# A change to a kernel

A Trainium2 kernel in raw Bass. Each change is traced through the code before it is run; then its result is given, and at the end why.

## The inputs

The reference program's inputs, by name, type and shape:

~~~text
L0_attn_hidden_states: float32 [8, 512, 128]
L0_attn_Wq: float32 [128, 128]
L0_attn_Wk: float32 [128, 128]
L0_attn_Wv: float32 [128, 128]
L0_attn_Wlr: float32 [32, 128]
L0_attn_Wg: float32 [128, 128]
L0_attn_Wo: float32 [128, 128]
L0_attn_cq: float32 [128, 4]
L0_attn_ck: float32 [128, 4]
L0_attn_cv: float32 [128, 4]
L0_attn_W_in_init: float32 [1, 4, 16, 8]
L0_attn_W_out_init: float32 [1, 4, 16, 8]
L0_attn_ln_g: float32 [8]
L0_attn_ln_b: float32 [8]
L0_ffn_W_router: float32 [8, 128]
L0_ffn_W_gate: float32 [8, 512, 128]
L0_ffn_W_up: float32 [8, 512, 128]
L0_ffn_W_down: float32 [8, 128, 512]
L1_attn_in_proj_w: float32 [128, 512]
L1_attn_conv_w: float32 [256, 1, 4]
L1_attn_conv_b: float32 [256]
L1_attn_x_proj_w: float32 [256, 96]
L1_attn_dt_proj_w: float32 [64, 256]
L1_attn_dt_proj_b: float32 [256]
L1_attn_A_log: float32 [256, 16]
L1_attn_D_param: float32 [256]
L1_attn_out_proj_w: float32 [256, 128]
L1_ffn_gate_w: float32 [128, 8]
L1_ffn_gate_b: float32 [8]
L1_ffn_w1: float32 [8, 128, 512]
L1_ffn_b1: float32 [8, 512]
L1_ffn_w2: float32 [8, 512, 128]
L1_ffn_b2: float32 [8, 128]
~~~

## The kernel

This version passes the check below. Parts that the changes do not touch are left out, as marked.

~~~python
from contextlib import ExitStack
import concourse.bass as bass
from concourse import mybir
F32 = mybir.dt.float32
BF16 = mybir.dt.bfloat16
I32 = mybir.dt.int32
U32 = mybir.dt.uint32
ALU = mybir.AluOpType
ACT = mybir.ActivationFunctionType
AX_X = mybir.AxisListType.X
P = 128
B, L, D = 8, 512, 128
T = B * L
NT = T // P
G4 = NT // 4
H, HD, DI, CH = 16, 8, 4, 16
NCH = L // CH
E = 8
F = 512
FC = F // P
CONV = 4
TILES_A = 2 * T // P + E
CAP = int(1.25 * T / E)
CT = CAP // P
DIN, NS, DTR = 256, 16, 64
XD = DTR + 2 * NS
GD = DIN // P
TPS = 3
# ... lines 29 to 34 stand in the diff
    a = ap.unsqueeze(axis)
    shape = list(a.shape)
    shape[axis] = n
    return a.broadcast_to(shape)
def flat(a):
    return a if len(a.shape) == 2 else a.rearrange("p a b -> p (a b)") if len(a.shape) == 3 else a.rearrange("p a b c -> p (a b c)")
class Region:
    def __init__(self, tile):
        self.cols, self.at = flat(tile), 0
    def take(self, *shape):
        n = 1
        for s in shape:
            n *= s
        a = self.cols[:, self.at:self.at + n]
        self.at += n
        assert self.at <= self.cols.shape[1]
        if len(shape) == 2:
            a = a.rearrange("p (a b) -> p a b", a=shape[0])
        if len(shape) == 3:
            a = a.rearrange("p (a b c) -> p a b c", a=shape[0], b=shape[1])
        return a
class Order:
    def __init__(self, eng, sem):
        self.eng, self.sem, self.base, self.n = eng, sem, 0, 0
    def mark(self, ins):
        self.n += 1
        ins.then_inc(self.sem, 1)
        return self.n
    def wait(self, n=None):
        n = self.n if n is None else n
        v = self.base + n
        self.eng.wait_ge(self.sem, v)
    def link(self, ins):
        self.mark(ins)
        self.wait()
# ... lines 70 to 76 left out
def build(nc, d):
    with ExitStack() as ctx:
        def sb(name, shape, dt=F32):
            return ctx.enter_context(nc.sbuf_tensor(name, shape, dt))
        def sem(name):
            return ctx.enter_context(nc.semaphore(name))
        def dram(name, shape):
# ... lines 84 to 90 stand in the diff
        slots_y1 = dram("slots_y1", [E * CAP, D])
        bc_scr = dram("bc_scr", [2 * 2 * NS, L])
        ps = ctx.enter_context(nc.psum_tensor("ps", [P, 8, 512], F32))
        ident = sb("ident", [P, P])
        upper = sb("upper", [P, P])
        ones = sb("ones", [P, P])
# ... lines 97 to 100 left out
        xn = sb("xn", [P, NT, D])
        xnT = sb("xnT", [P, T])
        stats = sb("stats", [P, NT, 6])
        mv = sb("mv", [P, NT, 2])
        rstd = sb("rstd", [P, NT])
        wproj = sb("wproj", [P, 4 * P])
        wlr = sb("wlr", [P, 2 * H])
        wo = sb("wo", [P, D])
        taps = sb("taps", [P, 3, CONV])
        ln_gb = sb("ln_gb", [P, 2])
        wrt = sb("wrt", [P, E])
        wg_a = sb("wg_a", [P, E * F])
        wu_a = sb("wu_a", [P, E * F])
        wd_a = sb("wd_a", [P, E * FC * D])
        cv = sb("cv", [P, 4, L])
        gateT = sb("gateT", [P, T])
        K = sb("K", [P, HD, L])
        V = sb("V", [P, HD, L])
        Q = sb("Q", [P, HD, L])
        O = sb("O", [P, HD, L])
        nrm = sb("nrm", [P, 2, L])
# ... lines 122 to 132 left out
        tl = sb("tl", [P, 3, E])
# ... lines 134 to 145 stand in the diff
        r = Region(xn[:])
        th, hid = r.take(TPS, F), r.take(TPS, F)
# ... lines 148 to 155 left out
        EK, EQ = r.take(DI, CH), r.take(DI, CH)
        VV = r.take(2, HD * CH)
# ... lines 158 to 163 stand in the diff
        WI, WO = sb("WI", [P, 2, DI * HD]), sb("WO", [P, 2, DI * HD])
        MK, MQ, ZK, ZQ = (sb(n, [P, CH]) for n in ("MK", "MQ", "ZK", "ZQ"))
# ... lines 166 to 171 left out
        a_neg, w_rt1, b_rt1, b_e1, b_e2 = r.take(GD, NS), r.take(E), r.take(E), r.take(E, FC), r.take(E)
# ... lines 173 to 201 left out
        x_loaded = sem("x_loaded")
# ... lines 203 to 209 left out
        ln_var = sem("ln_var")
        ln_std = sem("ln_std")
        xn_ready = sem("xn_ready")
        xnT_ps = sem("xnT_ps")
        xnT_copied = sem("xnT_copied")
# ... lines 215 to 231 left out
        logits_ps = sem("logits_ps")
        logits_ready = sem("logits_ready")
        probs_ready = sem("probs_ready")
        mask_ready = sem("mask_ready")
        ranks_ps = sem("ranks_ps")
        slots_ready = sem("slots_ready")
# ... lines 238 to 241 left out
        rec_k = sem("rec_k")
# ... lines 243 to 252 left out
        o_ps = sem("o_ps")
        o_copied = sem("o_copied")
# ... lines 255 to 261 left out
        hidT_copied = sem("hidT_copied")
# ... lines 263 to 279 stand in the diff
        out_stored = sem("out_stored")
        w1_loaded = sem("w1_loaded")
# ... lines 282 to 322 left out
        N_W1 = 13
# ... lines 324 to 367 left out
        def _(sp):
# ... lines 369 to 403 left out
            for k in range(TPS):
                sp.wait_ge(xg_used, k + 1)
                sp.dma_start(xg[:, k, :], slots_x[(TPS + k) * P:(TPS + k + 1) * P, :]).then_inc(xg_loaded[k], 16)
            with sp.Fori(1, ROUTED_STEPS - 1) as c:
                for k in range(TPS):
                    sp.wait_ge(xg_used, c * TPS + (k + 1))
                    sp.dma_start(xg[:, k, :], slots_x[bass.ds((c + 1) * (TPS * P) + k * P, P), :]).then_inc(xg_loaded[k], 16)
                    sp.wait_ge(y_copied, c * TPS + (k + 2 - TPS))
                    sp.dma_start(slots_y[bass.ds((c - 1) * (TPS * P) + k * P, P), :], yg[:, k, :]).then_inc(y_stored[k], 16)
# ... lines 413 to 428 stand in the diff
                             (flat(a_neg), "a_log"), (w_rt1, "w_rt1"), (b_rt1, "b_rt1"), (flat(b_e1), "b_e1"),
# ... lines 430 to 435 stand in the diff
                sp.dma_start(xg1[k], slots_x1[bass.ds(e * CAP, CAP), :].rearrange("(i p) c -> p i c", p=P)).then_inc(e1_loaded[k], 16)
# ... lines 437 to 442 left out
            def b_load(c, q):
# ... lines 444 to 447 left out
                at = NS * (c % 2) + q
                sp.dma_start(b_rows[:, 2 * (q % 2):2 * (q % 2) + 2, :].rearrange("p n t -> p (n t)"),
                             pair[at:at + 1, :].partition_broadcast(P).rearrange("p o t -> p (o t)")).then_inc(b_loaded[q % 2], 16)
            def c_load(c, q):
# ... lines 452 to 456 left out
                at = NS // 2 * (c % 2) + NS // 4 + q
# ... lines 458 to 496 left out
        def _(pool):
# ... lines 498 to 532 left out
            def q_product(c):
                pool.wait_ge(p3_ready, c)
                pool.wait_ge(q_ps, c)
                pq_of(pool, c).then_inc(pq_ready, 1)
            def o_product(c):
                pool.wait_ge(qh_ready, c + 1)
                pool.wait_ge(o_ps, c + 1)
                op_of(pool).then_inc(op_ready, 1)
            q_product(FIRST)
            with pool.Fori(FIRST, AFTER - 1) as c:
# ... lines 543 to 564 stand in the diff
                for j in range(2):
# ... lines 566 to 616 left out
                                                ).then_inc(y1_gathered[g], 16)
# ... lines 618 to 643 stand in the diff
                pe.wait_ge(xnT_copied, b + 1)
# ... lines 645 to 649 left out
                if b >= 1:
                    pe.wait_ge(gate_copied, b)
# ... lines 652 to 658 stand in the diff
                pe.wait_ge(xg_loaded[k], c * 16 - (FIRST - 1) * 16)
                since(pe, y_copied, c * TPS - FIRST * TPS + (k - 2))
                pe.transpose(ps[:, 0, 0:P], xg[:, k, :], ident[:]).then_inc(xg_used, 1)
# ... lines 662 to 694 left out
            def step(c, here, before=False, after=False):
                if here:
                    xg_T(c, 2)
                if before:
                    hid_T(c - 1, 2)
                q_sums(c, 0, 4)
                if before:
                    down(c - 1, 2)
                if here:
                    up(c, 2)
                q_sums(c, 4, HD)
                for k in range(2):
                    if after:
                        xg_T(c + 1, k)
                    if here:
                        hid_T(c, k)
                        down(c, k)
                    if after:
                        up(c + 1, k)
                    if k == 0:
                        o_sums(c)
            with pe.Fori(0, FIRST - 1) as c:
                step(c, False)
            step(FIRST - 1, False, after=True)
            step(FIRST, True, after=True)
# ... lines 720 to 741 stand in the diff
                if p == 0:
                    pe.wait_ge(e1_loaded[k], 48 * (e // 2 + 1))
                since(pe, moe_out, q)
                bank = ps[:, 7, :]
# ... lines 746 to 748 left out
                elif p < 10:
                    f, half = divmod(p - 2, 2)
                    m = pe.matmul(bank[:, 0:CAP // 2], w_e1[k][:, f * P:(f + 1) * P],
                                  xgT1[:, half * (CAP // 2):(half + 1) * (CAP // 2)], start=True, stop=True)
                elif p < 12:
                    half = p - 10
# ... lines 755 to 761 left out
            def inner(r, g):
                bank = ps[:, in_bank(r, g), :]
# ... lines 764 to 848 left out
            inner(0, 1)
# ... lines 850 to 855 stand in the diff
            delta(0, 0)
# ... lines 857 to 866 left out
        def _(act):
# ... lines 868 to 881 left out
            for cu in range(NCU):
# ... lines 883 to 889 left out
                if w == 2:
                    act.wait_ge(gate_ps, b + 1)
                    act.activation(gateT[:, b * L:(b + 1) * L], ps[:, 6, :], ACT.Copy).then_inc(gate_copied, 1)
                    act.wait_ge(lr_ps, b + 1)
                    if b >= 2:
                        act.wait_ge(lr_stored[b % 2], 16 * (b // 2))
# ... lines 896 to 902 stand in the diff
                if n == 1:
                    act.wait_ge(norm2, 1)
                act.activation(TMP, t[:], ACT.Square).then_inc(squared, 1)
            for n in range(2):
                act.wait_ge(norm2, n + 1)
                act.activation(nrm[:, n, :], nrm[:, n, :], ACT.Sqrt).then_inc(norm_root, 1)
# ... lines 909 to 920 left out
            def hT(c, k):
                act.wait_ge(hidT_ps, c * TPS - (FIRST * TPS - k - 1))
                act.activation(hidT[:, k, :], ps[:, 1 + 2 * k, :], ACT.Copy).then_inc(hidT_copied, 1)
            def y(c, k):
                act.wait_ge(y_ps, c * TPS - (FIRST * TPS - k - 1))
                act.wait_ge(y_stored[k], c * 16 - (FIRST - 1) * 16)
                act.activation(yg[:, k, :], ps[:, 0, 0:D], ACT.Copy).then_inc(y_copied, 1)
            def o_copy(c):
                act.wait_ge(o_ps, c + 2)
# ... lines 930 to 936 stand in the diff
                if start:
                    exp(E3[:, DI:2 * DI, :], rec_3, exp_3, temper)
                else:
                    exp(E3, rec_3, exp_3, temper)
                exp(EK, rec_k, exp_k)
                if not start:
                    o_copy(c - 1)
                if before:
                    y(c - 1, 1)
                if here:
                    xT(c, 2)
                if before:
                    hT(c - 1, 2)
                if not last:
                    act.activation(VC, packed(V, c, 1), ACT.Copy).then_inc(v_packed, 1)
                    act.activation(KK, packed(K, c, 2), ACT.Copy).then_inc(k_packed, 1)
                if before:
                    y(c - 1, 2)
                if here:
                    act.preload_act_table(ACT.Silu)
# ... lines 957 to 962 stand in the diff
                    xT(c + 1, 0)
                exp(EQ, rec_q, exp_q)
                if here:
                    hT(c, 0)
                if not last:
                    act.activation(VV.rearrange("p j (e l) -> p e j l", e=HD),
                                   V[:, :, bass.ds(c * CH, 2 * CH)].rearrange("p e (j l) -> p e j l", j=2), ACT.Copy).then_inc(v_pair, 1)
                if here:
                    y(c, 0)
                if after:
# ... lines 973 to 978 stand in the diff
            step(FIRST - 1, False, after=True)
            step(FIRST, True, after=True)
# ... lines 981 to 1011 stand in the diff
                bank = ps[:, 7, :]
# ... lines 1013 to 1015 left out
                elif p < 10:
                    f, half = divmod(p - 2, 2)
                    i = act.activation(hid1[:, f, half * (CAP // 2):(half + 1) * (CAP // 2)], bank[:, 0:CAP // 2], ACT.Relu,
                                       bias=b_e1[:, e, f:f + 1])
                elif p < 12:
                    half = p - 10
                    i = act.activation(yT1[:, half * (CAP // 2):(half + 1) * (CAP // 2)], bank[:, 0:CAP // 2], ACT.Identity,
                                       bias=b_e2[:, e:e + 1])
# ... lines 1024 to 1115 left out
            def scale(g):
# ... lines 1117 to 1124 left out
            for k, g in enumerate(LAST_ORDER):
                if k + 2 < G4:
                    scale(LAST_ORDER[k + 2])
                act.wait_ge(mix_ready, G4 + k + 1)
                v = flat(y1_first)[:, g * 512:(g + 1) * 512]
                act.activation(v, v, ACT.Silu).then_inc(mix_silu, 1)
        @block.vector
# ... lines 1132 to 1138 stand in the diff
                for i in range(NT):
# ... lines 1140 to 1151 stand in the diff
                else:
                    o.link(tt(lg, lgf, bc(b_rt1, 1, NT), ALU.add))
                o.link(dve.tensor_reduce(lmx[:], lg, AX_X, ALU.max))
                tt(lg, lg, bc(lmx[:], 2, E), ALU.subtract).then_inc(logits_ready, 1)
                dve.wait_ge(probs_ready, layer + 1)
# ... lines 1157 to 1169 left out
                for j in range(2):
                    o.mark(tt(w12[:, j, :], top[:, :, j], wsum[:], ALU.mult))
                    o.mark(tt(oh[:, j], bc(iota_e[:], 1, NT), bc(e12[:, j, :], 2, E), ALU.is_equal))
# ... lines 1173 to 1183 stand in the diff
                    o.link(dve.tensor_copy(tl_i[:], tl[:, 0, :]))
# ... lines 1185 to 1206 left out
                o.wait()
# ... lines 1208 to 1211 left out
                o.link(dve.tensor_scalar(kept[:], kept[:], -float(SKIP), float(SKIP), ALU.mult, ALU.add))
# ... lines 1213 to 1219 stand in the diff
                w, s = cu % 3, cu % 4
# ... lines 1221 to 1258 left out
            o.wait()
            o.mark(tt(PP[:, 0:DI], rows(K[:, :, 0:CH]), fast(WI[:, 1, :]), ALU.mult))
            o.wait()
            o.link(red(SK, PP[:, 0:DI], AX_X, ALU.add))
            o.mark(red(MK[:], over_D(SK), AX_X, ALU.max))
            o.mark(red(M3[:, DI:2 * DI], SK, AX_X, ALU.max))
# ... lines 1265 to 1271 stand in the diff
                n0 = c * TPS - FIRST * TPS
                def gated(k):
                    if not routed:
                        return
                    dve.wait_ge(gate_silu, n0 + (k + 1))
# ... lines 1277 to 1283 stand in the diff
                z_3 = o.mark(red(Z3[:, j:], E3[:, j:], AX_X, ALU.add))
                if first:
# ... lines 1286 to 1301 left out
                o.wait(l_k)
                h_k = o.mark(tt(EK, EK, bc(ZK[:], 1, DI), ALU.mult))
                o.wait(n_3)
                if first:
                    w_c = o.mark(dve.tensor_copy(SC[:, :, 0], X[:, DI * HD:2 * DI * HD]))
                else:
# ... lines 1308 to 1313 stand in the diff
                def q_softmax():
                    dve.wait_ge(q_ps, c + 1)
                    m_q = o.mark(red(MQ[:], ps[:, 7, 0:DI * CH].rearrange("p (D l) -> p l D", D=DI), AX_X, ALU.max))
                    o.wait(m_q)
                    tt(EQ, ps[:, 7, 0:DI * CH].rearrange("p (D l) -> p D l", D=DI), bc(MQ[:], 1, DI), ALU.subtract).then_inc(rec_q, 1)
# ... lines 1319 to 1326 left out
                def o_product():
                    dve.wait_ge(qh_ready, c + 1)
                    dve.wait_ge(o_ps, c + 1)
                    op_of(dve).then_inc(op_ready, 1)
# ... lines 1331 to 1341 left out
                o.wait(p_2)
                s_2 = o.mark(red(S2, PP, AX_X, ALU.add))
                o.wait(s_2)
                m_2 = o.mark(red(M2[:], S2, AX_X, ALU.max))
                o.wait(m_2)
# ... lines 1347 to 1352 stand in the diff
                o.wait(z_2)
                r_2 = o.mark(dve.reciprocal(Z2[:], Z2[:]))
# ... lines 1355 to 1364 stand in the diff
                w_1 = o.mark(dve.scalar_tensor_tensor(WI[:, 0, :], GR[:, 0], lr_of(0, c), WI[:, 1, :], ALU.mult, ALU.add))
                dve.wait_ge(pq_ready, c + 1)
                o.wait(w_1)
                w_2 = o.mark(dve.scalar_tensor_tensor(WI[:, 1, :], GR[:, 1], lr_of(0, c), WI[:, 0, :], ALU.mult, ALU.add))
                dve.wait_ge(k_packed, c + 1)
                o.wait(w_2)
# ... lines 1371 to 1374 left out
                o.wait(s_3)
                m_3 = o.mark(red(M3[:], S3, AX_X, ALU.max))
                m_k = o.mark(red(MK[:], over_D(SK), AX_X, ALU.max))
                o.wait(m_k)
                tt(EK, SK, bc(MK[:], 1, DI), ALU.subtract).then_inc(rec_k, 1)
# ... lines 1380 to 1432 stand in the diff
                dve.wait_ge(y0_used, c * NS + NS)
# ... lines 1434 to 1490 left out
            last = None
            for k, g in enumerate((*LAST_ORDER, None)):
                if g is not None:
                    y1, y2 = (flat(a)[:, g * 512:(g + 1) * 512] for a in (y1_first, xnT[:]))
# ... lines 1495 to 1513 left out
    r["ln_gb"] = c(np.stack([np.tile(a["L0_attn_ln_g"], H), np.tile(a["L0_attn_ln_b"], H)], axis=1))
# ... lines 1515 to 1547 left out
~~~

## The check

Each version is built for the chip and then run in the instruction-level simulator with its race detector on. The run must end, and the outputs must be finite and agree with the reference within bounds. A version can fail by a data race, a semaphore race, a deadlock, NaN or inf, wrong values, a read of memory that it has not written, or a refusal by the build. The simulator fills memory that was never written with NaN and refuses most reads of bytes that still belong to an earlier tile.

## Change 1, to the kernel above

~~~diff
--- before.py
+++ after.py
@@ -29,6 +29,8 @@
 ROUTED_STEPS = TILES_A // TPS
 FIRST = 3
 AFTER = FIRST + ROUTED_STEPS
+SPLIT = 3 * P
+PARTS = ((0, SPLIT), (SPLIT, L))
 EPS = 1e-5
 SKIP = 1 << 20
 def bc(ap, axis, n):
@@ -84,7 +86,7 @@
             return nc.dram_tensor(name, shape, F32).ap()
         qkv_scr = dram("qkv_scr", [3, P, T])
         lr_scr = dram("lr_scr", [2 * H, T])
-        o_scr = dram("o_scr", [P, T])
+        o_scr = [dram(f"o_scr{n}", [B * H, HD * (hi - lo)]) for n, (lo, hi) in enumerate(PARTS)]
         slots_x = dram("slots_x", [TILES_A * P, D])
         slots_y = dram("slots_y", [TILES_A * P, D])
         slots_x1 = dram("slots_x1", [E * CAP, D])
@@ -134,12 +136,17 @@
         tl_i = sb("tl_i", [P, E], I32)
         texp = sb("texp", [P, TILES_A])
         texp_i = sb("texp_i", [P, TILES_A], I32)
-        r = Region(O[:])
-        lg, mask, rank, keep = (r.take(NT, E) for _ in range(4))
-        oh, prod = (r.take(2, NT, E) for _ in range(2))
-        tot, inc = (r.take(E, NT) for _ in range(2))
-        tcmp = r.take(TILES_A, E)
-        zero = r.take(4 * D)
+        class Dispatch:
+            def __init__(self, tile):
+                r = Region(tile)
+                self.lg, self.mask, self.rank, self.keep = (r.take(NT, E) for _ in range(4))
+                self.oh, self.prod = (r.take(2, NT, E) for _ in range(2))
+                self.tot, self.inc = (r.take(E, NT) for _ in range(2))
+                self.rest = r
+        route = Dispatch(O[:]), Dispatch(Q[:])
+        tcmp = route[0].rest.take(TILES_A, E)
+        zero = route[0].rest.take(4 * D)
+        logit_bank, rank_bank = (0, 1), (1, 2)
         TMP = xnT[:].rearrange("p (e t) -> p e t", e=HD)
         r = Region(xnT[:])
         xg, xgT, yg = r.take(TPS, D), r.take(TPS, P), r.take(TPS, D)
@@ -158,6 +165,22 @@
         r = Region(LZ)
         OP = r.take(DI, HD, CH)
         S2, S3, E2, E3 = (r.take(2 * DI, CH) for _ in range(4))
+        o_sq = wd_a[:, 0:HD * SPLIT].rearrange("p (e t) -> p e t", e=HD)
+        oT = (wu_a[:, E * F - B * SPLIT:E * F].rearrange("p (b t) -> p b t", b=B),
+              wd_a[:, E * F - B * (L - SPLIT):E * F].rearrange("p (b t) -> p b t", b=B))
+        gate_bt = gateT[:].rearrange("p (b t) -> p b t", b=B)
+        groups = [(k, half) for k in range(L // P) for half in range(2)]
+        group_bank = (1, 2, 3, 4, 5, 6, 0, 7)
+        def group_tiles(g):
+            k, half = groups[g]
+            return [4 * b + k for b in range(4 * half, 4 * half + 4)]
+        def by_group(a, g):
+            k, half = groups[g]
+            return a.rearrange("p (b k) c -> p k b c", k=4)[:, k, 4 * half:4 * half + 4, :]
+        def oT_of(g):
+            k, half = groups[g]
+            n, at = (0, k * P) if k < 3 else (1, 0)
+            return oT[n][:, 4 * half:4 * half + 4, at:at + P], gate_bt[:, 4 * half:4 * half + 4, k * P:(k + 1) * P]
         X = sb("X", [P, 2 * DI * HD])
         r = Region(wproj[:])
         KK, VC = r.take(2 * CH, HD), r.take(CH, HD)
@@ -263,17 +286,20 @@
         y_ps = sem("y_ps")
         y_copied = sem("y_copied")
         y_stored = [sem(f"y_stored{k}") for k in range(TPS)]
+        o_mean_ps = sem("o_mean_ps")
         o_centred = sem("o_centred")
         o_squared = sem("o_squared")
+        o_var_ps = sem("o_var_ps")
         o_var = sem("o_var")
         o_root = sem("o_root")
         o_ready = sem("o_ready")
         o_stored = sem("o_stored")
         oT_loaded = sem("oT_loaded")
+        oT_scaled = sem("oT_scaled")
         oT_ready = sem("oT_ready")
         s_ps = sem("s_ps")
         s_used = sem("s_used")
-        y_gathered = sem("y_gathered")
+        y_gathered = [sem(f"y_gathered{g}") for g in range(G4)]
         mix_ready = sem("mix_ready")
         mix_silu = sem("mix_silu")
         x1_ready = sem("x1_ready")
@@ -413,16 +439,6 @@
             for j in range((ROUTED_STEPS - 2) * TPS, ROUTED_STEPS * TPS):
                 sp.wait_ge(y_copied, j + 2)
                 sp.dma_start(slots_y[j * P:(j + 1) * P, :], yg[:, j % TPS, :]).then_inc(y_stored[j % TPS], 16)
-            sp.wait_ge(o_centred, 1)
-            for g in range(4):
-                sp.dma_start(x[:, 8 * g:8 * g + 8, :],
-                             d["x"].rearrange("(i p) c -> p i c", p=P)[:, 8 * g:8 * g + 8, :]).then_inc(x_loaded, 16)
-            sp.wait_ge(o_ready, 1)
-            for b in range(B):
-                sp.dma_start(o_scr.rearrange("(h e) (b t) -> b h e t", h=H, b=B)[b],
-                             O[b * H:(b + 1) * H, :, :]).then_inc(o_stored, 16)
-            sp.wait_ge(o_stored, 16 * B)
-            sp.dma_start(K[:].rearrange("p a b -> p (a b)"), o_scr).then_inc(oT_loaded, 16)
             sp.wait_ge(y_copied, TILES_A + 1)
             for dst, src in ((w_inp, "w_in1"), (flat(w_x1), "w_x1"), (w_dt1[0:DTR, :], "w_dt1"), (flat(w_o1), "w_o1"),
                              (flat(cw_rows), "conv_rows"), (conv_b1, "conv_b1"), (dt_b1, "dt_b1"), (d_1, "d_1"),
@@ -430,6 +446,18 @@
                              (b_e2, "b_e2")):
                 src = d[src].partition_broadcast(P).rearrange("p o e -> p (o e)") if src in ("b_rt1", "conv_rows") else d[src]
                 sp.dma_start(dst, src).then_inc(w1_loaded, 16)
+            def turn(n):
+                lo, hi = PARTS[n]
+                sp.wait_ge(o_ready, n + 1)
+                sp.dma_start(o_scr[n].rearrange("p (e t) -> p e t", e=HD), O[:, :, lo:hi]).then_inc(o_stored, 16)
+                sp.wait_ge(o_stored, 16 * (n + 1))
+                sp.dma_start(oT[n], o_scr[n].rearrange("(b h) (e t) -> (h e) b t", h=H, e=HD)).then_inc(oT_loaded, 16)
+            turn(0)
+            sp.wait_ge(o_ps, NCH + 1)
+            for g in range(4):
+                sp.dma_start(x[:, 8 * g:8 * g + 8, :],
+                             d["x"].rearrange("(i p) c -> p i c", p=P)[:, 8 * g:8 * g + 8, :]).then_inc(x_loaded, 16)
+            turn(1)
             def expert_loads(e, k):
                 sp.dma_start(w_e1[k], d["w_e1"][bass.ds(e * P, P), :]).then_inc(e1_loaded[k], 16)
                 sp.dma_start(flat(w_e2[k]), d["w_e2"][:, bass.ds(e * FC * D, FC * D)]).then_inc(e1_loaded[k], 16)
@@ -543,22 +571,24 @@
                 o_product(c)
                 q_product(c + 1)
             o_product(AFTER - 1)
+            q_product(AFTER)
             def gather(lo, hi):
                 for i in range(lo, hi):
                     for j, dst in enumerate((xn[:], xnT[:].rearrange("p (i c) -> p i c", c=D))):
                         pool.indirect_dma_start(out=dst[:, i, :], out_offset=None, in_=slots_y,
                                                 in_offset=bass.IndirectOffsetOnAxis(ap=sl_put[:, j, i:i + 1], axis=0)
-                                                ).then_inc(y_gathered, 16)
+                                                ).then_inc(y_gathered[i // 4], 16)
+            for k in range(TPS):
+                pool.wait_ge(y_stored[k], 16 * (ROUTED_STEPS + 1))
             beside = 5
-            for c in range(AFTER, NCH):
-                pool.wait_ge(rec_k, c + 1)
-                if c == AFTER:
-                    for k in range(TPS):
-                        pool.wait_ge(y_stored[k], 16 * (ROUTED_STEPS + 1))
-                gather(beside * (c - AFTER), beside * (c + 1 - AFTER))
-            gather(beside * (NCH - AFTER), NT)
-            pool.wait_ge(oT_ready, 1)
-            pool.wait_ge(y_gathered, 16 * 2 * NT)
+            for c in range(AFTER, NCH - 1):
+                gather(beside * (c - AFTER), beside * (c - AFTER) + 2)
+                o_product(c)
+                q_product(c + 1)
+                gather(beside * (c - AFTER) + 2, beside * (c + 1 - AFTER))
+            gather(beside * (NCH - 1 - AFTER), NT)
+            for g in range(G4):
+                pool.wait_ge(y_gathered[g], 16 * 8)
             pool.wait_ge(slots_ready, 2)
             pool.wait_ge(xn_ready, 2 * NT)
             for i in range(NT):
@@ -618,26 +648,23 @@
         @block.tensor
         def _(pe):
             pe.wait_ge(consts_ready, 6)
-            def transposes(layer):
-                for g in range(G4):
-                    n = layer * G4 + g
-                    if n >= 2:
-                        pe.wait_ge(xnT_copied, n - 1)
-                    for j in range(4):
-                        i = 4 * g + j
-                        pe.wait_ge(xn_ready, layer * NT + i + 1)
-                        t = pe.transpose(ps[:, g % 2, j * P:(j + 1) * P], xn[:, i, :], ident[:])
-                    t.then_inc(xnT_ps, 1)
-            def router(layer, w):
-                pe.wait_ge(xnT_copied, (layer + 1) * G4)
-                for i in range(NT):
-                    m = pe.matmul(ps[:, 0, i * E:(i + 1) * E], xnT[:, i * P:(i + 1) * P], w, start=True, stop=True)
-                m.then_inc(logits_ps, 1)
+            def logits(layer, tiles, w):
+                for i in tiles:
+                    m = pe.matmul(ps[:, logit_bank[layer], i * E:(i + 1) * E], xnT[:, i * P:(i + 1) * P], w, start=True, stop=True)
+                return m
+            def ranks(layer):
                 pe.wait_ge(mask_ready, layer + 1)
-                mk = mask.rearrange("p i e -> p (i e)")
-                pe.matmul(ps[:, 1, 0:NT * E], upper[:], mk, start=True, stop=True).then_inc(ranks_ps, 1)
-                pe.matmul(ps[:, 0, 0:NT * E], ones[:], mk, start=True, stop=True).then_inc(ranks_ps, 1)
-            transposes(0)
+                mk = route[layer].mask.rearrange("p i e -> p (i e)")
+                pe.matmul(ps[:, rank_bank[layer], 0:NT * E], upper[:], mk, start=True, stop=True).then_inc(ranks_ps, 1)
+                pe.matmul(ps[:, logit_bank[layer], 0:NT * E], ones[:], mk, start=True, stop=True).then_inc(ranks_ps, 1)
+            for g in range(G4):
+                if g >= 2:
+                    pe.wait_ge(xnT_copied, g - 1)
+                for j in range(4):
+                    i = 4 * g + j
+                    pe.wait_ge(xn_ready, i + 1)
+                    t = pe.transpose(ps[:, g % 2, j * P:(j + 1) * P], xn[:, i, :], ident[:])
+                t.then_inc(xnT_ps, 1)
             pe.wait_ge(w_loaded, 16 * 7)
             for b in range(B):
                 rhs = xnT[:, b * L:(b + 1) * L]
@@ -652,7 +679,9 @@
                     pe.wait_ge(lr_copied, b)
                 pe.matmul(ps[:, 6, :], wproj[:, 3 * P:4 * P], rhs, start=True, stop=True).then_inc(gate_ps, 1)
                 pe.matmul(ps[0:2 * H, 7, :], wlr[:], rhs, start=True, stop=True).then_inc(lr_ps, 1)
-            router(0, wrt[:])
+            pe.wait_ge(xnT_copied, G4)
+            logits(0, range(NT), wrt[:]).then_inc(logits_ps, 1)
+            ranks(0)
             pe.wait_ge(slots_ready, 1)
             pe.wait_ge(we_loaded, 16 * 3)
             def xg_T(c, k):
@@ -720,22 +749,54 @@
             with pe.Fori(FIRST + 1, AFTER - 1) as c:
                 step(c, True, before=True, after=True)
             step(AFTER - 1, True, before=True)
+            def over_e(a, bank, n):
+                for e in range(HD):
+                    m = pe.matmul(ps[:, bank, 0:n], ident[:], a[:, e, :], start=(e == 0), stop=(e == HD - 1))
+                return m
+            def o_mean(n, bank):
+                lo, hi = PARTS[n]
+                pe.wait_ge(o_copied, hi // CH + 1)
+                over_e(O[:, :, lo:hi], bank, hi - lo).then_inc(o_mean_ps, 1)
+            def o_variance(n, bank):
+                lo, hi = PARTS[n]
+                pe.wait_ge(o_squared, n + 1)
+                over_e(o_sq[:, :, 0:hi - lo], bank, hi - lo).then_inc(o_var_ps, 1)
+            def attention_out(g):
+                pe.wait_ge(oT_ready, g + 1)
+                a = oT_of(g)[0]
+                for j in range(4):
+                    m = pe.matmul(ps[:, group_bank[g], j * P:(j + 1) * P], a[:, j, :], wo[:], start=True, stop=True)
+                m.then_inc(s_ps, 1)
+            def turn(g):
+                pe.wait_ge(xn_ready, NT + 4 * g + 4)
+                pe.wait_ge(s_used, g + 1)
+                for j, i in enumerate(group_tiles(g)):
+                    t = pe.transpose(ps[:, group_bank[g], j * P:(j + 1) * P], xn[:, i, :], ident[:])
+                t.then_inc(xnT_ps, 1)
+            def route_group(g):
+                pe.wait_ge(xnT_copied, G4 + g + 1)
+                m = logits(1, group_tiles(g), w_rt1)
+                if g == G4 - 1:
+                    m.then_inc(logits_ps, 1)
+            o_mean(0, 1)
             step(AFTER, False, before=True)
-            with pe.Fori(AFTER + 1, NCH) as c:
+            o_variance(0, 2)
+            for c in range(AFTER + 1, NCH - 1):
                 step(c, False)
-            pe.wait_ge(oT_ready, 1)
-            oT = K[:].rearrange("p a b -> p (a b)")
+            for g in range(6):
+                attention_out(g)
+            step(NCH - 1, False)
+            o_mean(1, 0)
+            o_variance(1, 7)
+            pe.wait_ge(w1_loaded, 16 * N_W1)
             for g in range(G4):
-                if g >= 2:
-                    pe.wait_ge(s_used, g - 1)
-                for j in range(4):
-                    i = 4 * g + j
-                    m = pe.matmul(ps[:, 1 + g % 2, j * P:(j + 1) * P], oT[:, i * P:(i + 1) * P], wo[:], start=True, stop=True)
-                m.then_inc(s_ps, 1)
-            transposes(1)
-            pe.wait_ge(w1_loaded, 16 * N_W1)
-            router(1, w_rt1)
-            pe.wait_ge(slots_ready, 2)
+                turn(g)
+                if g >= 1:
+                    route_group(g - 1)
+                if g == 3:
+                    attention_out(6)
+                    attention_out(7)
+            route_group(G4 - 1)
             def piece(q):
                 e, p = divmod(q, PIECES)
                 k = e % 2
@@ -850,6 +911,7 @@
             pe.wait_ge(conv1_done, 2)
             inner(0, 2)
             inner(0, 3)
+            ranks(1)
             pe.wait_ge(res_ready, 2)
             low_rank(0, 0)
             pe.wait_ge(xd_copied, 1)
@@ -896,7 +958,7 @@
                     act.activation(LR[0:2 * H, b % 2, :], ps[0:2 * H, 7, :], ACT.Copy).then_inc(lr_copied, 1)
             silu(NCU - 1)
             act.wait_ge(logits_ready, 1)
-            act.activation(lg, lg, ACT.Exp).then_inc(probs_ready, 1)
+            act.activation(route[0].lg, route[0].lg, ACT.Exp).then_inc(probs_ready, 1)
             act.wait_ge(heads_loaded, 16 * 4 * B)
             act.wait_ge(logits_ps, 1)
             for n, t in enumerate((K, Q)):
@@ -930,7 +992,7 @@
                 act.activation(O[:, :, bass.ds(c * CH, CH)], ps[:, 7, 0:HD * CH].rearrange("p (d l) -> p d l", d=HD), ACT.Copy).then_inc(o_copied, 1)
             def packed(a, c, n):
                 return a[:, :, bass.ds(c * CH, n * CH)].rearrange("p e t -> p t e")
-            def step(c, here, before=False, after=False, start=False, last=False):
+            def step(c, here, before=False, after=False, start=False, last=False, early=None, late=None):
                 def exp(t, ready, done, scale=1.0):
                     act.wait_ge(ready, c + 1)
                     act.activation(t, t, ACT.Exp, scale=scale).then_inc(done, 1)
@@ -957,6 +1019,8 @@
                     for k in range(TPS):
                         silu_gate(c, k)
                     act.preload_act_table(ACT.Exp)
+                if early:
+                    early()
                 if not last:
                     exp(E2, rec_2, exp_2, temper)
                 if after:
@@ -973,6 +1037,8 @@
                     xT(c + 1, 1)
                 if here:
                     hT(c, 1)
+                if late:
+                    late()
             step(0, False, start=True)
             with act.Fori(1, FIRST - 1) as c:
                 step(c, False)
@@ -981,31 +1047,72 @@
             with act.Fori(FIRST + 1, AFTER - 1) as c:
                 step(c, True, before=True, after=True)
             step(AFTER - 1, True, before=True)
-            step(AFTER, False, before=True)
-            with act.Fori(AFTER + 1, NCH - 1) as c:
-                step(c, False)
+            def o_square(n):
+                lo, hi = PARTS[n]
+                act.wait_ge(o_centred, n + 1)
+                act.activation(o_sq[:, :, 0:hi - lo], O[:, :, lo:hi], ACT.Square).then_inc(o_squared, 1)
+            def o_deviation(n):
+                lo, hi = PARTS[n]
+                act.wait_ge(o_var, n + 1)
+                act.activation(nrm[:, 0, lo:hi], nrm[:, 0, lo:hi], ACT.Sqrt).then_inc(o_root, 1)
+            def first_deviation():
+                act.preload_act_table(ACT.Sqrt)
+                o_deviation(0)
+                act.preload_act_table(ACT.Exp)
+            def oT_scale(gs):
+                for g in gs:
+                    act.wait_ge(oT_loaded, 16 * (g // 6 + 1))
+                    a = oT_of(g)[0]
+                    act.activation(a, a, ACT.Identity, scale=ln_gb[:, 0:1], bias=ln_gb[:, 1:2]).then_inc(oT_scaled, 1)
+            def decay_rates():
+                act.wait_ge(w1_loaded, 16 * N_W1)
+                o.link(act.activation(a_neg, a_neg, ACT.Exp))
+                o.link(act.activation(a_neg, a_neg, ACT.Copy, scale=-1.0))
+            step(AFTER, False, before=True, late=lambda: o_square(0))
+            step(AFTER + 1, False, early=first_deviation)
+            step(AFTER + 2, False, early=decay_rates, late=lambda: oT_scale(range(6)))
+            step(AFTER + 3, False)
             step(NCH - 1, False, last=True)
             o_copy(NCH - 1)
-            act.wait_ge(o_centred, 1)
-            for k in range(TPS):
-                act.wait_ge(y_stored[k], 16 * (ROUTED_STEPS + 1))
-            act.activation(V[:], O[:], ACT.Square).then_inc(o_squared, 1)
-            act.wait_ge(o_var, 1)
-            act.activation(nrm[:, 0, :], nrm[:, 0, :], ACT.Sqrt).then_inc(o_root, 1)
-            for g in range(G4):
-                act.wait_ge(mix_ready, g + 1)
-                v = flat(xn[:])[:, g * 512:(g + 1) * 512]
-                act.activation(v, v, ACT.Silu).then_inc(mix_silu, 1)
-            act.wait_ge(w1_loaded, 16 * N_W1)
-            act.wait_ge(ln_var, 2)
-            act.activation(rstd[:], rstd[:], ACT.Sqrt).then_inc(ln_std, 1)
-            for g in range(G4):
+            def mix_silus(gs):
+                for g in gs:
+                    act.wait_ge(mix_ready, g + 1)
+                    v = xn[:, 4 * g:4 * g + 4, :]
+                    act.activation(v, v, ACT.Silu).then_inc(mix_silu, 1)
+            def ln_root(g):
+                act.wait_ge(ln_var, g + 2)
+                v = by_group(rstd[:].unsqueeze(2), g)
+                act.activation(v, v, ACT.Sqrt).then_inc(ln_std, 1)
+            def xnT_copy(g):
+                k, half = groups[g]
                 act.wait_ge(xnT_ps, G4 + g + 1)
-                act.activation(xnT[:, g * 512:(g + 1) * 512], ps[:, g % 2, :], ACT.Copy).then_inc(xnT_copied, 1)
-            o.link(act.activation(a_neg, a_neg, ACT.Exp))
-            o.link(act.activation(a_neg, a_neg, ACT.Copy, scale=-1.0))
+                act.activation(xnT[:].rearrange("p (b k t) -> p k b t", b=B, k=4)[:, k, 4 * half:4 * half + 4, :],
+                               ps[:, group_bank[g], :].rearrange("p (b t) -> p b t", b=4), ACT.Copy).then_inc(xnT_copied, 1)
+            act.preload_act_table(ACT.Silu)
+            mix_silus(range(4))
+            o_square(1)
+            mix_silus(range(4, G4))
+            act.preload_act_table(ACT.Sqrt)
+            o_deviation(1)
+            ln_root(0)
+            ln_root(1)
+            xnT_copy(0)
+            ln_root(2)
+            xnT_copy(1)
+            ln_root(3)
+            xnT_copy(2)
+            ln_root(4)
+            oT_scale((6, 7))
+            xnT_copy(3)
+            ln_root(5)
+            xnT_copy(4)
+            xnT_copy(5)
+            ln_root(6)
+            ln_root(7)
+            xnT_copy(6)
+            xnT_copy(7)
             act.wait_ge(logits_ready, 2)
-            act.activation(lg, lg, ACT.Exp).then_inc(probs_ready, 1)
+            act.activation(route[1].lg, route[1].lg, ACT.Exp).then_inc(probs_ready, 1)
             def piece(q):
                 e, p = divmod(q, PIECES)
                 act.wait_ge(moe_ps, q + 1)
@@ -1132,7 +1239,7 @@
         def _(dve):
             o = Order(dve, dve_order)
             tt = dve.tensor_tensor
-            def layernorm(layer):
+            def layernorm():
                 for i in range(NT):
                     o.mark(dve.bn_stats(stats[:, i, :], x[:, i, :]))
                 o.wait()
@@ -1140,12 +1247,14 @@
                     o.mark(dve.bn_aggr(mv[:, i, :], stats[:, i, :]))
                 o.wait()
                 dve.tensor_scalar_add(rstd[:], mv[:, :, 1], EPS).then_inc(ln_var, 1)
-                dve.wait_ge(ln_std, layer + 1)
+                dve.wait_ge(ln_std, 1)
                 o.link(dve.reciprocal(rstd[:], rstd[:]))
                 for i in range(NT):
                     dve.tensor_scalar(xn[:, i, :], x[:, i, :], mv[:, i, 0:1], rstd[:, i:i + 1], ALU.subtract, ALU.mult).then_inc(xn_ready, 1)
             def dispatch(layer):
-                lgf = ps[:, 0, 0:NT * E].rearrange("p (i e) -> p i e", e=E)
+                r = route[layer]
+                lg, mask, rank, keep, oh, prod, tot, inc = r.lg, r.mask, r.rank, r.keep, r.oh, r.prod, r.tot, r.inc
+                lgf = ps[:, logit_bank[layer], 0:NT * E].rearrange("p (i e) -> p i e", e=E)
                 dve.wait_ge(logits_ps, layer + 1)
                 if layer == 0:
                     o.link(dve.tensor_copy(lg, lgf))
@@ -1173,11 +1282,11 @@
                 o.wait()
                 tt(mask, oh[:, 0], oh[:, 1], ALU.add).then_inc(mask_ready, 1)
                 dve.wait_ge(ranks_ps, 2 * layer + 2)
-                o.link(dve.tensor_copy(tot, ps[:, 0, 0:NT * E].rearrange("p (i e) -> p e i", e=E)))
+                o.link(dve.tensor_copy(tot, ps[:, logit_bank[layer], 0:NT * E].rearrange("p (i e) -> p e i", e=E)))
                 o.link(dve.tensor_tensor_scan(flat(inc), flat(first_of_e[:]), flat(tot), 0.0, ALU.mult, ALU.add))
                 o.link(tt(tot, inc, tot, ALU.subtract))
                 o.link(tt(rank, tot.rearrange("p e i -> p i e"),
-                          ps[:, 1, 0:NT * E].rearrange("p (i e) -> p i e", e=E), ALU.add))
+                          ps[:, rank_bank[layer], 0:NT * E].rearrange("p (i e) -> p i e", e=E), ALU.add))
                 if layer == 0:
                     o.link(dve.tensor_scalar(tl[:, 0, :], inc[:, :, NT - 1], float(P - 1), 1.0 / P, ALU.add, ALU.mult))
                     o.link(dve.tensor_scalar_add(tl[:, 0, :], tl[:, 0, :], -0.5 + 0.5 / P))
@@ -1213,7 +1322,7 @@
                 o.link(tt(slot[:], slot[:], kept[:], ALU.add))
                 dve.tensor_copy(sl_put[:], slot[:]).then_inc(slots_ready, 1)
             dve.wait_ge(x_loaded, 64)
-            layernorm(0)
+            layernorm()
             dve.wait_ge(w_loaded, 16 * 7)
             dve.tensor_scalar_add(taps[:, :, 3], taps[:, :, 3], 1.0).then_inc(taps_ready, 1)
             for cu in range(NCU):
@@ -1265,7 +1374,7 @@
             o.wait()
             tt(EK, SK, bc(MK[:], 1, DI), ALU.subtract).then_inc(rec_k, 1)
             tt(E3[:, DI:2 * DI, :], SK, bc(M3[:, DI:2 * DI], 2, CH), ALU.subtract).then_inc(rec_3, 1)
-            def step(c, routed, first=False, last=False):
+            def step(c, routed, first=False, last=False, alone=False, early=None, late=None):
                 ts = bass.ds(c * CH, CH)
                 kc, vc = K[:, :, ts], V[:, :, ts]
                 lr_of = lambda j, c: LR[:, j, bass.ds(c * CH, 1)]
@@ -1277,7 +1386,7 @@
                     dve.wait_ge(gu_ps, n0 * 2 + (2 * k + 2))
                     tt(hid[:, k, :], th[:, k, :], ps[:, 2 + 2 * k, :], ALU.mult).then_inc(hid_ready, 1)
                 o.wait(o.n)
-                if not routed:
+                if alone:
                     pq_of(dve, c).then_inc(pq_ready, 1)
                 dve.wait_ge(exp_3, c + 1)
                 j = DI if first else 0
@@ -1308,6 +1417,8 @@
                     w_c = o.mark(dve.scalar_tensor_tensor(SC[:, :, 0], GR[:, 2], lr_of(1, c - 1), WO[:, 1, :], ALU.mult, ALU.add))
                 o.wait(h_k)
                 x_k = o.mark(tt(steps_of(SC)[:, :, :, 1:CH + 1], bc(vc, 1, DI), bc(EK, 2, HD), ALU.mult))
+                if early:
+                    early()
                 dve.wait_ge(op_ready, c + 1)
                 o.wait(x_k)
                 run = o.mark(dve.tensor_tensor_scan(flat(CS), flat(seg[:]), flat(SC), 0.0, ALU.mult, ALU.add))
@@ -1347,6 +1458,8 @@
                 tt(E2, S2, bc(M2[:], 2, CH), ALU.subtract).then_inc(rec_2, 1)
                 q_softmax()
                 gated(0)
+                if late:
+                    late()
                 dve.wait_ge(exp_2, c + 1)
                 z_2 = o.mark(red(Z2[:], E2, AX_X, ALU.add))
                 g_2 = o.mark(tt(G2, bc(kc, 1, 2 * DI), bc(E2, 2, HD), ALU.mult))
@@ -1355,10 +1468,10 @@
                 q_apply(q_sum())
                 o.wait(g_2)
                 s_2 = o.mark(red(both(GR[:, 0:2]), G2, AX_X, ALU.add))
-                if routed:
+                if alone:
+                    o_product()
+                else:
                     gated(1)
-                else:
-                    o_product()
                 o.wait(s_2)
                 n_2 = o.mark(tt(both(GR[:, 0:2]), both(GR[:, 0:2]), bc(Z2[:], 2, HD), ALU.mult))
                 o.wait(n_2)
@@ -1380,53 +1493,101 @@
                 tt(E3, S3, bc(M3[:], 2, CH), ALU.subtract).then_inc(rec_3, 1)
                 gated(2)
             PER_R = PER_P = 30
-            step(0, False, first=True)
-            for lo, hi, routed in ((1, FIRST, False), (FIRST, AFTER, True), (AFTER, NCH - 1, False)):
+            step(0, False, first=True, alone=True)
+            for lo, hi, routed in ((1, FIRST, False), (FIRST, AFTER, True)):
                 first, per = o.total(), PER_R if routed else PER_P
                 with dve.Fori(lo, hi) as c:
                     o.loop(c, first - lo * per, per)
-                    step(c, routed)
+                    step(c, routed, alone=not routed)
                 o.end(first, per, hi - lo)
+            def o_centre(n):
+                lo, hi = PARTS[n]
+                dve.wait_ge(o_mean_ps, n + 1)
+                dve.scalar_tensor_tensor(O[:, :, lo:hi], bc(ps[:, (1, 0)[n], 0:hi - lo], 1, HD), -1.0 / HD, O[:, :, lo:hi],
+                                         ALU.mult, ALU.add).then_inc(o_centred, 1)
+            def o_var_of(n):
+                lo, hi = PARTS[n]
+                dve.wait_ge(o_var_ps, n + 1)
+                dve.tensor_scalar(nrm[:, 0, lo:hi], ps[:, (2, 7)[n], 0:hi - lo], 1.0 / HD, EPS, ALU.mult, ALU.add).then_inc(o_var, 1)
+            def o_scale(n):
+                lo, hi = PARTS[n]
+                dve.wait_ge(o_root, n + 1)
+                o.link(dve.reciprocal(nrm[:, 0, lo:hi], nrm[:, 0, lo:hi]))
+                tt(O[:, :, lo:hi], O[:, :, lo:hi], bc(nrm[:, 0, lo:hi], 1, HD), ALU.mult).then_inc(o_ready, 1)
+            def gates(gs):
+                for g in gs:
+                    dve.wait_ge(oT_scaled, g + 1)
+                    a, gate = oT_of(g)
+                    tt(a, a, gate, ALU.mult).then_inc(oT_ready, 1)
+            step(AFTER, False, late=lambda: o_centre(0))
+            step(AFTER + 1, False, early=lambda: o_var_of(0), late=lambda: o_scale(0))
+            step(AFTER + 2, False)
+            step(AFTER + 3, False, late=lambda: gates(range(6)))
             step(NCH - 1, False, last=True)
             o.wait()
-            dve.wait_ge(o_copied, NCH + 1)
-            dT = lambda a: a.rearrange("p e t -> p t e")
-            o.link(dve.tensor_reduce(nrm[:, 0, :], dT(O[:]), AX_X, ALU.add))
-            o.link(dve.tensor_scalar(nrm[:, 0, :], nrm[:, 0, :], 1.0 / HD, None, ALU.mult))
-            tt(O[:], O[:], bc(nrm[:, 0, :], 1, HD), ALU.subtract).then_inc(o_centred, 1)
-            dve.wait_ge(o_squared, 1)
-            o.link(dve.tensor_reduce(nrm[:, 0, :], dT(V[:]), AX_X, ALU.add))
-            dve.tensor_scalar(nrm[:, 0, :], nrm[:, 0, :], 1.0 / HD, EPS, ALU.mult, ALU.add).then_inc(o_var, 1)
-            dve.wait_ge(o_root, 1)
-            o.link(dve.reciprocal(nrm[:, 0, :], nrm[:, 0, :]))
-            tt(O[:], O[:], bc(nrm[:, 0, :], 1, HD), ALU.mult).then_inc(o_ready, 1)
-            def combine(g, y1, y2):
-                r = lambda a: flat(a)[:, g * 512:(g + 1) * 512].rearrange("p (i c) -> p i c", c=D)
-                a, b2 = r(y1), r(y2)
+            def combine(g):
+                a, b2 = xn[:, 4 * g:4 * g + 4, :], xnT[:].rearrange("p (i c) -> p i c", c=D)[:, 4 * g:4 * g + 4, :]
+                dve.wait_ge(y_gathered[g], 16 * 8)
                 o.mark(tt(a, a, bc(w12[:, 0, 4 * g:4 * g + 4], 2, D), ALU.mult))
                 o.link(tt(b2, b2, bc(w12[:, 1, 4 * g:4 * g + 4], 2, D), ALU.mult))
                 tt(a, a, b2, ALU.add).then_inc(mix_ready, 1)
-            dve.wait_ge(y_gathered, 16 * 2 * NT)
-            for g in range(G4):
-                combine(g, xn[:], xnT[:])
-            oT = K[:].rearrange("p a b -> p (a b)")
-            dve.wait_ge(oT_loaded, 16)
-            o.link(dve.tensor_scalar(oT, oT, ln_gb[:, 0:1], ln_gb[:, 1:2], ALU.mult, ALU.add))
-            tt(oT, oT, gateT[:], ALU.mult).then_inc(oT_ready, 1)
-            dve.wait_ge(x_loaded, 128)
-            for g in range(G4):
-                v = flat(xn[:])[:, g * 512:(g + 1) * 512]
-                xs = x[:, 4 * g:4 * g + 4, :].rearrange("p i c -> p (i c)")
+            def add_group(g):
+                v, xs = by_group(xn[:], g), by_group(x[:], g)
                 dve.wait_ge(s_ps, g + 1)
-                dve.wait_ge(mix_silu, g + 1)
-                i = tt(v, v, ps[:, 1 + g % 2, :], ALU.mult)
-                i.then_inc(s_used, 1)
+                dve.wait_ge(mix_silu, G4)
+                tt(v, v, ps[:, group_bank[g], :].rearrange("p (b c) -> p b c", b=4), ALU.mult).then_inc(s_used, 1)
                 dve.wait_ge(s_used, g + 1)
-                tt(xs, xs, v, ALU.add).then_inc(x1_ready, 1)
-            dve.wait_ge(x1_ready, G4)
+                return o.mark(tt(xs, xs, v, ALU.add))
+            def group_stats(g, added):
+                o.wait(added)
+                for i in group_tiles(g):
+                    o.mark(dve.bn_stats(stats[:, i, :], x[:, i, :]))
+                o.wait()
+                for i in group_tiles(g):
+                    o.mark(dve.bn_aggr(mv[:, i, :], stats[:, i, :]))
+                o.wait()
+                dve.tensor_scalar_add(by_group(rstd[:].unsqueeze(2), g), by_group(mv[:], g)[:, :, 1:2], EPS).then_inc(ln_var, 1)
+            def group_norm(g):
+                dve.wait_ge(ln_std, g + 2)
+                v = by_group(rstd[:].unsqueeze(2), g)
+                o.link(dve.reciprocal(v, v))
+                for i in group_tiles(g):
+                    dve.tensor_scalar(xn[:, i, :], x[:, i, :], mv[:, i, 0:1], rstd[:, i:i + 1], ALU.subtract, ALU.mult).then_inc(xn_ready, 1)
             dve.wait_ge(w1_loaded, 16 * N_W1)
             tt(w_cv, cw_rows, bc(w_inp[:, 0:DIN], 1, CONV), ALU.mult).then_inc(w_cv_ready, 1)
-            layernorm(1)
+            for g in range(3):
+                combine(g)
+            o_centre(1)
+            for g in range(3, G4):
+                combine(g)
+            o_var_of(1)
+            dve.wait_ge(x_loaded, 128)
+            a0 = add_group(0)
+            a1 = add_group(1)
+            o_scale(1)
+            group_stats(0, a0)
+            group_stats(1, a1)
+            group_norm(0)
+            a = add_group(2)
+            group_norm(1)
+            group_stats(2, a)
+            a = add_group(3)
+            group_norm(2)
+            group_stats(3, a)
+            a = add_group(4)
+            group_norm(3)
+            group_stats(4, a)
+            a = add_group(5)
+            gates((6, 7))
+            group_norm(4)
+            group_stats(5, a)
+            a6 = add_group(6)
+            group_norm(5)
+            a7 = add_group(7)
+            group_stats(6, a6)
+            group_stats(7, a7)
+            group_norm(6)
+            group_norm(7)
             dispatch(1)
             def finish(c, s):
                 dve.wait_ge(y1_used, units_before(c) + units(c))
~~~

### Trace

1. Hunks in order.
   - Constants: `SPLIT`=384, `PARTS`=((0,384),(384,512)). `o_scr` becomes two DRAM tensors.
   - `Dispatch`: routing scratch on O (layer 0) and Q (layer 1), `logit_bank` (0,1), `rank_bank` (1,2).
   - Aliases: `o_sq` = wd_a 0:3072, `oT` = wu_a 1024:4096 and wd_a 3072:4096, plus the group helpers and `group_bank`.
   - Semaphores: `o_mean_ps`, `o_var_ps`, `oT_scaled`, and `y_gathered` becomes 8.
   - SP: w1 loads move up, then turn(0), x reload, turn(1).
   - Pool: products for chunks 27 to 31, gathers interleaved.
   - PE: mean and variance by matmul, attention_out, per-group turn and route, `ranks(1)` after `inner(0, 3)`.
   - ACT: squares, roots, `oT_scale`, `decay_rates`, per-group `ln_root` and `xnT_copy`.
   - DVE: `alone`/`early`/`late`, centre/var/scale, per-group add, stats, norm.

2. Numbers: NT=32, G4=8, NCH=32, ROUTED_STEPS=24, AFTER=27. Unrolled steps are 27, 28, 29, 30 and 31 on DVE and ACT. PE runs 27, range(28,31), then 31. None is lost or doubled.

3. Scratch on O: 4·256 + 2·512 + 2·256 = 2560, `tcmp` 576 gives 3136, `zero` 512 gives 3648, under 4096. Q takes 2560. The local `r` inside `__init__` does not disturb the outer `r`, which is reassigned to `Region(xnT[:])`.

4. Products. Does each chunk get exactly one `pq` and one `op`? Pool's loop ends with q_product(26), then `o_product(AFTER - 1)` does 26 and `q_product(AFTER)` does 27. Trips c=27..30 do o(27..30), q(28..31). DVE passes `alone=False` there, so it issues neither. For 31, pq comes from Pool. o_product(31) must come from the `last` path of DVE, in lines left out; it had to be there or at the visible `o_product()` site. The old call also had `last=True`, and the site at `if alone` lies past work a last step has no use for. That path is not printed and not altered.

5. Does Pool start gathering too early without `rec_k`? Gathers write xn and xnT, which hold th, hid, xg, yg. Pool waits `y_stored[k]` ≥ 16·25 for all k. The last store follows y_copied 73, the ACT copy of down(26,2), which follows the reads of hidT and hid. SP issues these stores before anything new. Those printed uses close. `y_gathered[i // 4]` gets 4 tiles × 2 × 16 = 128 = 16·8. Each wait is for the full total, so partial DMA counts cannot satisfy it.

6. Mean of part 0. `pe.wait_ge(o_copied, hi // CH + 1)` is 25; with the offset seen in the old `NCH + 1`, chunks 0..23 are copied. Bank 1's earlier reader is hT(26,0), awaited before down(26,0). Bank 2's reader is the DVE gate, awaited by hid_T. `over_e` opens with start at e=0 and adds 7 more with no other group in that bank. `o_centre` has one PSUM input, shape [P,8,384], and computes O − sum/8.

7. `o_sq` over wd_a: is down(26,2) still reading? ACT waits `y_ps` for y(26,2) within step 27 before `late`, and PE matmuls complete in order by the Trainium skill's TensorE page. Part 1 rewrites `o_sq` after ACT passed o_var 1, which follows PE's variance read. The wu_a DMA follows o_ready 1, later still.

8. Cycle check, steps 27 and 28. DVE late 27 needs o_mean_ps 1, issued before PE step 27. ACT late 27 needs o_centred 1. PE variance needs o_squared 1 and comes after o_sums(27), which needs Pool o_product(27), which needs q_apply in DVE step 27, after o_centre(0). DVE early 28 waits o_var_ps 1; ACT early 28 waits o_var 1 before exp E2, and DVE late 28 waits o_root 1 before exp_2. No cycle.

9. Steps 29 and 30. ACT late 29 waits oT_loaded 16: SP needs o_ready 1 (DVE late 28), then one store awaited at 16 before the load. DVE gates in late 30 need oT_scaled 6. PE's o_sums(30) needs q_apply after the gates, and the gates need only ACT and SP. PE then waits oT_ready 1..6. This closes.

10. DRAM layout. Rows are (b h), columns (e t). "(h e) b t" merges h with stride 8w and e with stride w, giving partition h·8+e, matching `ln_gb` tiled over H. Group g=6 gives k=3, oT[1] at 0, tiles 3, 7, 11, 15; `gate_bt` columns 384:512. The pair agrees.

11. x reload at o_ps 33. Old code waited o_centred. After the last o_sums, the OP operand is consumed. The aliases of x are in lines left out; the last sum depends on op_ready, hence on the last scan and EQ. The printed lines show no later scratch user.

12. Tail banks. o_mean(1) uses bank 0 after o_copied 33, and ACT read y out of bank 0 earlier in its FIFO. o_variance(1) uses bank 7 after o_squared 2, behind o_copy(31) on ACT. attention_out(6) and (7) wait oT_ready 7 and 8, after o_centre(1) and o_var_of(1). turn(g) waits s_used g+1 before overwriting its bank. Logits go to bank 1 only after xnT_copied 9, when group 0's copy has left it.

13. Tail cycle, run by hand. ACT: root0, root1, copy0, root2, copy1, root3, copy2, root4, scale(6,7), copy3, root5, copy4, copy5, root6, root7, copy6, copy7.
   - norm0 lets turn(0), copy0, root2; norm2 then passes.
   - stats3 lets root3 (after copy1, turn(1)); norm3 passes; stats4 lets root4.
   - gates(6,7) need scale(6,7), which needs copy2 (turn(2), norm2) and oT_loaded 32 (o_scale(1), done). Passes.
   - add6 needs s_ps 7: PE is past turn(3) and route(2). root5 needs copy3. norm5 passes, so turn(5) and copy5 pass, then root6 and root7.
   No cycle. Earlier, ACT o_square(1) needs o_centred 2, before combine(3), and o_var_of(1) after combine(7) needs only that.

14. Data in the tail. Silu of xn waits mix_ready g+1; add_group waits mix_silu 8, so strided groups see all rows. group_stats waits the marked add, then group_norm overwrites xn. xnT_copy comes after norm0, past every combine read of xnT. `by_group(mv[:], g)[:, :, 1:2]` and rstd are both [P,4,1]. ln_var and ln_std run 2..9, matching `g + 2`. xn_ready reaches 64.

15. Does `ranks(1)` after `inner(0, 3)` deadlock or lose bank 1? DVE blocks in dispatch(1) on ranks_ps 4. PE first needs `conv1_done` 2; its producer and `in_bank` are left out. If DVE made it after dispatch, PE would hang; w_cv_ready at least is incremented before. route_group(7) waits xnT_copied 16, so every other bank is free. Nothing printed shows a conflict.

16. Early w1 loads, `nrm` in steps 28 on, and the now unincremented `x1_ready`: the destinations, any aliases of nrm and other waiters are in lines left out. The only printed wait on x1_ready went with its increments. `oT[0]` starting at 1024 leaves exactly CONV·DIN = 1024 columns, consistent with a planned layout.

17. Forecast: no printed line yields a fault. Riskiest visible access is `o_sq` and `oT` over the expert weights, closed by `y_ps` awaited before `late` and by `sp.wait_ge(o_ready, n + 1)`. Remaining doubt lies in unseen aliases and in the delayed `ranks(1)`.

Verdict before the run: it passes the check (chance of passing: 75 in 100).

### Result

The version passed the check. It also gave the right result on a Trainium2 chip.

## Why change 1 passed

A near version failed with a semaphore race:

~~~text
SemaphoreRace: DVE (I-7296) waits for semaphore $187 y_gathered >= 128, which can be met by Pool (I-869) (incremented it to 16), Pool (I-872) (incremented it to 32), Pool (I-875) (incremented it to 48), Pool (I-878) (incremented it to 64), Pool (I-887) (incremented it to 80), Pool (I-890) (incremented it to 96), Pool (I-893) (incremented it to 112), Pool (I-896) (incremented it to 128) and also by Pool (I-1037) (incremented it to 784), Pool (I-1040) (incremented it to 800), Pool (I-1043) (incremented it to 816), Pool (I-1046) (incremented it to 832), Pool (I-1049) (incremented it to 848), Pool (I-1052) (incremented it to 864), Pool (I-1055) (incremented it to 880), Pool (I-1058) (incremented [cut]
~~~

From that version to this one:

~~~diff
--- before.py
+++ after.py
@@ -300,5 +300,5 @@
         s_ps = sem("s_ps")
         s_used = sem("s_used")
-        y_gathered = sem("y_gathered")
+        y_gathered = [sem(f"y_gathered{g}") for g in range(G4)]
         mix_ready = sem("mix_ready")
         mix_silu = sem("mix_silu")
@@ -578,5 +578,5 @@
                         pool.indirect_dma_start(out=dst[:, i, :], out_offset=None, in_=slots_y,
                                                 in_offset=bass.IndirectOffsetOnAxis(ap=sl_put[:, j, i:i + 1], axis=0)
-                                                ).then_inc(y_gathered, 16)
+                                                ).then_inc(y_gathered[i // 4], 16)
             for k in range(TPS):
                 pool.wait_ge(y_stored[k], 16 * (ROUTED_STEPS + 1))
@@ -588,5 +588,6 @@
                 gather(beside * (c - AFTER) + 2, beside * (c + 1 - AFTER))
             gather(beside * (NCH - 1 - AFTER), NT)
-            pool.wait_ge(y_gathered, 16 * 2 * NT)
+            for g in range(G4):
+                pool.wait_ge(y_gathered[g], 16 * 8)
             pool.wait_ge(slots_ready, 2)
             pool.wait_ge(xn_ready, 2 * NT)
@@ -1527,5 +1528,5 @@
             def combine(g):
                 a, b2 = xn[:, 4 * g:4 * g + 4, :], xnT[:].rearrange("p (i c) -> p i c", c=D)[:, 4 * g:4 * g + 4, :]
-                dve.wait_ge(y_gathered, 16 * 2 * 4 * (g + 1))
+                dve.wait_ge(y_gathered[g], 16 * 8)
                 o.mark(tt(a, a, bc(w12[:, 0, 4 * g:4 * g + 4], 2, D), ALU.mult))
                 o.link(tt(b2, b2, bc(w12[:, 1, 4 * g:4 * g + 4], 2, D), ALU.mult))
~~~

The place most easily broken is the DVE's per-group wait while later gathers are still in flight. `combine(g)` needs only tiles 4g to 4g+3. Each tile has two gathers of 16, so a group adds 4 × 2 × 16 = 128. `then_inc(y_gathered[i // 4], 16)` gives each group its own semaphore, and `dve.wait_ge(y_gathered[g], 16 * 8)` asks for that semaphore's full total. No other group's DMA can supply part of it.

The near version used one semaphore and waited for `16 * 2 * 4 * (g + 1)`. The message shows the wait for 128, `combine(0)`, met by the first eight gathers (16 to 128) and also by later ones such as I-1037, which took it to 784: the 49th gather, likely tile 24. The message applies this rule: a wait must not be reachable by an increment that it did not count, unless that increment is ordered after the wait or after the increments that the wait counted.

The Trainium skill's DMA page gives the physical reason: a DMA's engines finish independently, so a later DMA's increments can fill an earlier one's count while its data is stale. It asks for one semaphore per in-flight slot. No chip run of the near version is shown.

The kernel before the change also shared one `y_gathered`. It was protected because every printed wait was for the full `16 * 2 * NT` = 1024.

The trace in hindsight. Step 5 decided it: it counted 4 tiles × 2 × 16 = 128 = 16·8 and noted that each wait is for the full total. Step 17 nevertheless named `o_sq` and `oT` as the riskiest access, not the gathers.

Step 4 rested on a left-out `last` path for `o_product(31)`. Step 11 rested on unseen aliases of x, step 15 on the left-out producer of `conv1_done` and on `in_bank`, and step 16 on load destinations and aliases of `nrm`. The simulator pass settles these for the checker. The chip run gave the right result, which does not by itself show that those accesses are ordered on every run.

To carry over. When one wait for all of a stream of DMAs is split into waits for parts of it while later DMAs are in flight, check that each part has its own semaphore and each wait equals that semaphore's full total, or that every increment a wait does not count is ordered after that wait or after the increments it counts.
